# A change to a kernel

A Trainium2 kernel in raw Bass. Each change is traced through the code before it is run; then its result is given, and at the end why.

## The inputs

From the reference program:

~~~python
kernel_name = 'mk_recurrent_d1_jaxref_r4_6749d9'
~~~

The reference program's inputs, by name, type and shape:

~~~text
L0_attn_x: float32 [8, 512, 512]
L0_attn_Wq: float32 [512, 512]
L0_attn_bq: float32 [512]
L0_attn_Wk: float32 [512, 512]
L0_attn_bk: float32 [512]
L0_attn_Wv: float32 [512, 512]
L0_attn_bv: float32 [512]
L0_attn_Wo: float32 [512, 512]
L0_attn_bo: float32 [512]
L0_ffn_SU_ug: float32 [512]
L0_ffn_SU_dp: float32 [2048]
L0_ffn_Wscale_ug: float32 [4096]
L0_ffn_Wscale_dp: float32 [512]
L0_ffn_W_up: float32 [2048, 512]
L0_ffn_W_gate: float32 [2048, 512]
L0_ffn_W_down: float32 [512, 2048]
~~~

## The kernel

This version passes the check below. Parts that the changes do not touch are left out, as marked.

~~~python
from contextlib import ExitStack
import concourse.bass as bass
from concourse import mybir
F32 = mybir.dt.float32
F16 = mybir.dt.float16
BF16 = mybir.dt.bfloat16
I32 = mybir.dt.int32
ALU = mybir.AluOpType
ACT = mybir.ActivationFunctionType
AX_X = mybir.AxisListType.X
REDUCE_MAX = bass.bass_isa.ReduceOp.max
P = 128
CHUNKS, T, D = 8, 512, 512
F = 2048
HEAD_DIM = D // 16
KB = D // P
TB = T // P
NI = F // P
EPS = 1e-5
PAIRS = CHUNKS // 2
FP = NI // 2
QKV_GROUPS = 6
GROUPS = QKV_GROUPS + 2 * FP
LOADS = GROUPS + 2 * (KB + 1)
RING = (1, 2, 3, 4, 0)
X_SCALE = 256.0
TOP, TOP_SUM = 14, 12
TINY, TINY_ROOT = 27, 77
TINY_SQUARE = 2.0 ** -100
EXPONENT = 0x7F800000
ROOT_BITS = 127 << 22
INVERSE_ROOT_BITS, NEWTON_STEPS = 0x5F3759DF, 3
MARGIN = 1.02
BK, BV, BQ, SU_UG, SU_DP, WS_GATE, WS_UP = 0, 4, 8, 12, 16, 32, 48
VECS = 64
K, V, Q, O = range(4)
IS_GATE, IS_UP = 3, 4
GATE, UP = 0, 1
HI, LO = 0, 1
B11, B21, B22, T1, T2, T3, T4 = range(7)
B12 = T1
PLAIN_B = ((B11, B12), (B21, B22))
S1, S2, S3, S4, A11, A12, A22 = range(7)
PRODUCTS = ((A11, B11), (S2, T2), (S3, T3), (S1, T1), (A12, B21), (S4, B22), (A22, T4))
FIRST_BLOCKS = ((0, B12), (0, B22), (1, B12), (1, B22), (0, B11), (0, B21), (1, B11), (1, B21))
FIRST_CHUNKS = (1, 0)
FIRST_TOKENS = {B11: 0, B21: 1, B12: 2, B22: 3}
ROW_OF, CHUNK_OF = (1, 0, 0, 1), (1, 0, 1, 0)
TILE_OF = tuple(2 * r + c for r, c in zip(ROW_OF, CHUNK_OF))
SEED_TILE, W_TILE, U_TILE, FIRST_TILE = 1, 2, 3, 0
PLAIN_BANKS = (1, 2, 3, 0)
FOLD_BANK, DOWN_FOLD_BANK, NORM_BANK = (4, 5), (6, 7), 7
D_BANK = (7, 0, 1, 2)
R_BANK = (3, 4, 5, 6)
QUADS = (0, 2, 1, 3)
DOWN_FROM, DOWN_EVERY = 20, 16
SCALE_DOWN_AT, FOLD_DOWN_AT, TAKE_DOWN_AT = 4, (7, 9, 11, 13), (9, 11, 13, 14)
DOWN_HIGH_AT, DOWN_LOW_AT = 14, 15
S_TILES = (2, 6, 10) + tuple(4 * g + 1 for g in range(6, GROUPS))
S_EARLY = len(S_TILES)
S_OWN = 3
def kind_of(g):
    return g % 3 if g < QKV_GROUPS else IS_GATE + (g - QKV_GROUPS) % 2
ON_ACT = (K, Q, IS_GATE)
def tiles_before(p, g):
    return 4 * (p * sum(kind_of(j) in ON_ACT for j in range(GROUPS)) + sum(kind_of(j) in ON_ACT for j in range(g)))
def nth(p, g):
    return GROUPS * (p - 1) + g
def down_of(n):
    e, at = divmod(n - DOWN_FROM, DOWN_EVERY)
    return (e, at) if 0 <= e < KB else (None, None)
def slot_of(p, n):
    return RING[(LOADS * (p - 1) + n) % len(RING)]
def loads_into(p, n):
    return (4 if slot_of(p, n) in (3, 4) else 0) + (LOADS * (p - 1) + n) // len(RING) + 1
def build(nc, x, wk_t, wv_t, wq_t, wo_t, ug_t, down_t, vecs, rows, ident_in, hada_in, out):
    scr_g = nc.dram_tensor("scr_g", (GROUPS, P, 4096), F16, kind="Internal").ap()
    scr_f = nc.dram_tensor("scr_f", (2 * FP, P, 1024), F32, kind="Internal").ap()
    scr_d = nc.dram_tensor("scr_d", (KB, P, KB, 1024), F16, kind="Internal").ap()
    scr_o = nc.dram_tensor("scr_o", (P, 4096), F16, kind="Internal").ap()
    with ExitStack() as ctx_stack:
        def sb(name, shape, dt=F32):
            return ctx_stack.enter_context(nc.sbuf_tensor(name, shape, dt))
        def sem(name):
            return ctx_stack.enter_context(nc.semaphore(name))
# ... lines 86 to 103 left out
        def attn_unkept():
            return ring[:, 4, 0:2048].bitcast(BF16)
        def squares(i):
            return (s_f if i % 2 == 0 else gate_g)[:, :, :].rearrange("p a n -> p (a n)").bitcast(BF16)
        def stage(q):
            return (s_f if q % 4 < 2 else gate_g)[:, q % 2, :]
        amax = sb("amax", [P, 12])
        amax_all = sb("amax_all", [P, 12])
        M_SU, M_GATE, M_UP, M_COEF, M_DOWN = 4, 5, 6, 7, 8
# ... lines 113 to 133 left out
        bank = [ctx_stack.enter_context(nc.psum_tensor(f"bank{i}", [P, 512], F32)) for i in range(8)]
# ... lines 135 to 175 left out
        def half_slot(n):
            return ring[:, n // 2, 2048 * (n % 2):2048 * (n % 2) + 2048]
        def first_piece(n):
            return half_slot(n % 3).rearrange("p (s k r n) -> p s k r n", s=2, k=KB, r=2)
# ... lines 180 to 182 left out
        def weight_of(slot, s, b, kk):
            if b < A11:
                return ring[:, slot, 2048:4096].rearrange("p (s o k n) -> p s o k n", s=2, o=4, k=2)[:, s, b, kk, :]
            plain = ring[:, slot, 0:2048].rearrange("p (s k r n) -> p s k r n", s=2, k=KB, r=2)
            return plain[:, s, kk + (0 if b == A11 else 2), 1 if b == A22 else 0, :]
        def quad(slot):
            return ring[:, slot, :].rearrange("p (e k s n) -> p e k s n", e=KB, k=KB, s=2)
        def o_weight(slot):
            return ring[:, slot, :].rearrange("p (k s n) -> p k s n", k=KB, s=2)
        def raw_down(e):
            return ring[:, 3 + e % 2, :].bitcast(F32).rearrange("p (k n) -> p k n", k=NI)
        def free_tokens(b0, b1, dt):
            return xops[:, :, :, b0:b1, :].rearrange("p a s b n -> p (a s) (b n)").bitcast(dt)
        down_squares = free_tokens(T2, T3, BF16)
        fly_down = free_tokens(T3, T4 + 1, F32).rearrange("p r (k n) -> p r k n", k=KB)
        def made_down(e):
            return ring[:, 3 + e % 2, :].rearrange("p (k s n) -> p k s n", k=NI, s=2)
        def ctx_f(n):
            return ctx[:, n + 1, :]
        def ctx_s(n):
            return ctx[:, n, :].bitcast(F16).rearrange("p (s n) -> p s n", s=2)
        def tokens(c):
            return x[c, :, :].rearrange("(t p) d -> p t d", p=P)
        def attn_rows(w, fp):
            return w.rearrange("p k (r f n) -> p f k r n", r=2, f=2)[:, fp, :, :, :]
        def tile(g, j):
            return work[:, 4 * (g % 3) + j, :]
        def exp_tile(n):
            return work[:, 12 + n % 2, :]
        def plain_bank(g, j):
            return bank[PLAIN_BANKS[(4 * g + j) % len(PLAIN_BANKS)]]
        def wait_taken(eng, p, g, j):
            kind = kind_of(g)
            if kind in ON_ACT:
                eng.wait_ge(act_tiles, tiles_before(p, g) + j + 1)
            elif kind == V:
                eng.wait_ge(kv_made, 8 * p + 4 * (g // 3) + j + 1)
            else:
                eng.wait_ge(h_made, 32 * p + 4 * ((g - QKV_GROUPS) // 2) + j + 1)
# ... lines 222 to 235 left out
        def tile_in(eng, p, g, j):
            if p == 0:
                eng.wait_ge(plain_done, 4 * g + j + 1)
                return plain_bank(g, j)[:, :]
            eng.wait_ge(summed, 7 * nth(p, g) + (3, 5, 6, 7)[j])
            return tile(g, j)
        @block.sync
        def _(sp):
            def store_stage(q):
                n, k0 = QKV_GROUPS + q // 2, 0 if q % 2 else 2
                sp.wait_ge(stage_made, q + 1)
                dst = scr_f[n - QKV_GROUPS, :, 256 * k0:256 * k0 + 512]
                sp.dma_start(dst, stage(q)).then_inc(stage_stored[q % 4], 16)
            def store_piece(n):
                sp.wait_ge(piece_made, n + 1)
                sp.dma_start(scr_g[n, :, 0:2048], half_slot(n % 3)).then_inc(piece_stored[n % 3], 16)
            def load_down(e):
                if e == 1:
                    sp.wait_ge(attn_squared, 3)
                elif e >= 2:
                    sp.wait_ge(d_stored[e - 2], 16)
                sp.dma_start(raw_down(e), down_t[e, :, :, :]).then_inc(d_loaded[e], 16)
            def store_down(e):
                sp.wait_ge(d_made, e + 1)
                src = made_down(e).rearrange("p (q k) s n -> p q (k s n)", q=KB)
                sp.dma_start(scr_d[:, :, e, :].rearrange("q p n -> p q n"), src).then_inc(d_stored[e], 16)
            def load_first_quad(n):
                if n == 0:
                    for e in range(KB):
                        sp.wait_ge(d_stored[e], 16)
                elif n >= 2:
                    sp.wait_ge(quad_done, n - 1)
                src = scr_d[QUADS[n % KB], :, :, :].rearrange("p e n -> p (e n)")
                sp.dma_start(ring[:, 3 + n % 2, :], src).then_inc(slot_loaded[3 + n % 2], 16)
            def wait_used(p, n):
                cc, q = divmod(n - GROUPS, KB + 1)
                if n < GROUPS:
                    sp.wait_ge(product_done, 7 * nth(p, n) + 7)
                elif q < KB:
                    sp.wait_ge(quad_done, KB * (2 * p + cc) + q + 1)
                else:
                    sp.wait_ge(o_done, TB * (2 * p + cc + 1))
# ... lines 278 to 298 left out
            def load_x(p):
                sp.wait_ge(h_ready, 32 * p)
                for c in range(2):
                    sp.dma_start(x_ln[:, TB * c:TB * c + TB, :], tokens(2 * p + c)).then_inc(x_ln_loaded[c], 16)
            def load_res(c):
                for t in range(TB):
                    if c:
                        sp.wait_ge(out_stored[t], 16 * c)
                    else:
                        sp.wait_ge(o_made, 1)
                    sp.dma_start(x_res[:, t, :], x[c, t * P:(t + 1) * P, :]).then_inc(x_res_loaded[t], 16)
            def store(c):
                for t in range(TB):
                    sp.wait_ge(out_ready, 4 * c + t + 1)
                    sp.dma_start(out[c, t * P:(t + 1) * P, :], x_res[:, t, :]).then_inc(out_stored[t], 16)
# ... lines 314 to 355 left out
            for p in range(1, PAIRS):
                for n in range(LOADS):
                    load(p, n)
                    if n == len(RING) - 1:
                        store(2 * p - 1)
                        load_res(2 * p)
                    if n == GROUPS + 4 and p < PAIRS - 1:
                        load_x(p + 1)
                store(2 * p)
# ... lines 365 to 372 left out
            def rstd_of(p):
                pool.wait_ge(var_ready, p)
                pool.tensor_tensor(rstd[:, :], var_eps[:, :], minus_half[:, :], ALU.pow).then_inc(rstd_ready, 1)
            def all_max(a, b):
                return pool.partition_all_reduce(amax_all[:, a:b], amax[:, a:b], P, REDUCE_MAX)
            def ctx_max_of(p):
                pool.wait_ge(ctx_max_ready, p + 1)
                pool.partition_all_reduce(ctx_max_all[:, :], ctx_max[:, 8:9], P, REDUCE_MAX) \
                    .then_inc(ctx_max_all_ready, 1)
            def down_bound(e):
                pool.wait_ge(d_squared, e + 1)
                all_max(M_DOWN + e, M_DOWN + e + 1).then_inc(d_bounded, 1)
# ... lines 385 to 399 left out
            def store_sums(n):
                pool.wait_ge(s_made, n + 1)
                pool.dma_start(scr_g[n, :, 2048:4096], half_slot(5)).then_inc(s_stored, 16)
# ... lines 403 to 429 left out
        def _(act):
            def square_attn(m):
                act.wait_ge(attn_raw_loaded[m], 16)
                if m:
                    act.wait_ge(attn_squared, m)
                act.activation(attn_unkept(), raw_attn[m].rearrange("p a n -> p (a n)"), ACT.Square,
                               accum_out=amax[:, m:m + 1]).then_inc(attn_squared, 1)
            def first_x_high(a):
                kk, b = FIRST_BLOCKS[a]
                act.wait_ge(xp_done, 4 if a < 4 else 8)
                src = bank[(R_BANK if kk else D_BANK)[FIRST_TOKENS[b]]]
                act.activation(xops[:, kk, HI, b, :], src[:, :], ACT.Copy).then_inc(x_hi, 1)
# ... lines 442 to 455 left out
            def t_high(p, kk):
                n = 2 * p + kk
                act.wait_ge(t_made, 4 * (n - 2) + 4)
                act.activation(xops[:, kk, HI, T1:T4 + 1, :], t_sums, ACT.Copy).then_inc(x_hi, 1)
            def wait_half_slot(n):
                if n >= 3:
                    act.wait_ge(plain_done, 4 * n - 8)
                    act.wait_ge(piece_stored[n % 3], 16 * (n // 3))
            def attn_high(n):
                m = n % 3
                act.wait_ge(attn_scaled, m + 1)
                wait_half_slot(n)
                act.activation(first_piece(n)[:, HI, :, :, :], attn_rows(raw_attn[m], n // 3), ACT.Copy,
                               scale=s_attn[:, m:m + 1]).then_inc(attn_hi, 1)
            def square(i):
                act.wait_ge(ug_loaded[i], 16)
                if i >= 2:
                    act.wait_ge(normed, i - 1)
                act.activation(squares(i), raw_ug[:, i, :, :, :].rearrange("p m k n -> p (m k n)"), ACT.Square) \
                    .then_inc(squared, 1)
            def ug_high(n, second):
                q, k0 = 2 * (n - QKV_GROUPS) + second, 0 if second else 2
                act.wait_ge(fold_done, q + 1)
                if q < 4:
                    act.wait_ge(normed, FP)
                else:
                    act.wait_ge(stage_stored[q % 4], 16 * (q // 4))
                    act.wait_ge(piece_made, n - 1)
                if q == 0:
                    act.wait_ge(su_ready, 1)
                for k in range(2):
                    at, m = slice(256 * k, 256 * k + 256), (n - QKV_GROUPS) % 2
                    last = act.activation(stage(q)[:, at], bank[FOLD_BANK[q % 2]][:, at], ACT.Copy,
                                          scale=su_out[:, m, k0 + k:k0 + k + 1])
                last.then_inc(stage_made, 1)
                wait_half_slot(n)
                act.wait_ge(stage_made, q + 1)
                act.activation(first_piece(n)[:, HI, k0:k0 + 2, :, :].rearrange("p k r n -> p (k r n)"), stage(q),
                               ACT.Copy).then_inc(ug_hi, 1)
            def s_high(n):
                act.wait_ge(s_summed, n + 1)
                if n:
                    act.wait_ge(s_stored, 16 * n)
                src = s_sum.rearrange("p o k n -> p (o k n)")
                if n < QKV_GROUPS:
                    last = act.activation(s_out[:, HI, :], src, ACT.Copy, scale=s_attn[:, n % 3:n % 3 + 1])
                else:
                    last = act.activation(s_out[:, HI, :], src, ACT.Copy)
                last.then_inc(s_hi, 1)
            def square_down(e):
                act.wait_ge(d_loaded[e], 16)
                if e:
                    act.wait_ge(d_squared, e)
                act.activation(down_squares, raw_down(e).rearrange("p (r k) n -> p r (k n)", r=KB), ACT.Square,
                               accum_out=amax[:, M_DOWN + e:M_DOWN + e + 1]).then_inc(d_squared, 1)
            def down_high(e):
                for a in range(2):
                    act.wait_ge(d_scaled, 4 * e + 2 * a + 2)
                    if not a:
                        act.wait_ge(d_folded, 4 * e + 4)
                    act.activation(made_down(e)[:, 8 * a:8 * a + 8, HI, :].rearrange("p (r k) n -> p r k n", r=2),
                                   fly_down[:, 2 * a:2 * a + 2, :, :], ACT.Copy).then_inc(d_hi, 1)
            def o_high():
                act.wait_ge(o_scaled, 1)
                act.wait_ge(plain_done, 4 * GROUPS)
                act.wait_ge(piece_stored[0], 16 * 8)
                act.wait_ge(piece_stored[1], 16 * 7)
                act.activation(o_weight(0)[:, :, HI, :], raw_o, ACT.Copy, scale=s_attn[:, O:O + 1]).then_inc(o_hi, 1)
            def copy_p1(p, g):
                act.wait_ge(product_done, 7 * nth(p, g) + 1)
                wait_free(act, p, g, SEED_TILE)
                act.activation(tile(g, SEED_TILE), bank[0][:, :], ACT.Copy).then_inc(p1_copied, 1)
            def take_k_or_q(p, g, j):
                m, fp = g % 3, g // 3
                f = fp + 2 * ROW_OF[j]
                n = 16 * p + 8 * fp + (4 if m == Q else 0) + j
                b = BK if m == K else BQ
                src = tile_in(act, p, g, j)
                if n % 16 >= 2:
                    act.wait_ge(phi_made, n - 1)
                act.activation(exp_tile(n), src, ACT.Exp, bias=vec[:, b + f:b + f + 1], scale=i_attn[:, m:m + 1])
                if p == 0:
                    wait_free(act, p, g, j)
                act.activation(tile(g, j), src, ACT.Relu, bias=vec[:, b + f:b + f + 1], scale=i_attn[:, m:m + 1]) \
                    .then_inc(act_tiles, 1)
            def take_gate(p, g, j):
                if p == 0 and g == QKV_GROUPS:
                    act.wait_ge(coef_ready, 1)
                at = (g - QKV_GROUPS) // 2 + 8 * ROW_OF[j]
                src = tile_in(act, p, g, j)
                if p == 0:
                    wait_free(act, p, g, j)
                act.activation(tile(g, j), src, ACT.Silu, scale=gate_out[:, at:at + 1]).then_inc(act_tiles, 1)
            def hidden_high(p, g, j):
                i = (g - QKV_GROUPS) // 2
                act.wait_ge(h_made, 32 * p + 4 * i + j + 1)
                if p:
                    act.wait_ge(quad_done, 2 * KB * p)
                act.activation(h[:, i, TILE_OF[j], HI, :], tile(g, j), ACT.Copy).then_inc(h_hi, 1)
            def take(p, g, j):
                kind = kind_of(g)
                if kind in (K, Q):
                    take_k_or_q(p, g, j)
                elif kind == IS_GATE:
                    take_gate(p, g, j)
                elif kind == IS_UP:
                    hidden_high(p, g, j)
            def late_high(n):
                if n >= 0 and kind_of(n // 4) == IS_UP:
                    hidden_high(0, n // 4, n % 4)
            def first_group(g):
                for j in range(4):
                    e, at = down_of(4 * g + j)
                    after = down_of(4 * g + j + 3)
                    if kind_of(g) != IS_UP:
                        take(0, g, j)
                    late_high(4 * g + j - 2)
                    if g == 0 and j == 2:
                        square(2)
                    elif g == 1 or (g == 2 and j == 0):
                        square(3 + 4 * (g - 1) + j)
                    if j == 0 and g < 4:
                        attn_high(g + 2)
                    if j in (1, 3) and QKV_GROUPS <= g + 2 < GROUPS:
                        ug_high(g + 2, j // 2)
                    if after[1] == 0:
                        square_down(after[0])
                    if at == DOWN_HIGH_AT:
                        down_high(e)
                    if 4 * g + j - 1 in S_TILES:
                        s_high(S_TILES.index(4 * g + j - 1))
            def group(p, g):
                if g:
                    take(p, g - 1, 2)
                copy_p1(p, g)
                if g:
                    take(p, g - 1, 3)
                take(p, g, 0)
                take(p, g, 1)
            def silu_outs(c):
                for t in range(TB):
                    act.wait_ge(z_ready, 4 * c + t + 1)
                    act.activation(gate_g[:, t % 2, :], gate_g[:, t % 2, :], ACT.Silu).then_inc(gate_ready, 1)
            square_attn(K)
            attn_high(0)
            for a in range(8):
                first_x_high(a)
            square_attn(V)
            square_attn(Q)
            attn_high(1)
            square(0)
            square(1)
            act.wait_ge(vec_loaded, 16)
            for g in range(GROUPS):
                first_group(g)
            late_high(4 * GROUPS - 2)
            late_high(4 * GROUPS - 1)
            s_high(S_EARLY)
            o_high()
            s_high(S_EARLY + 1)
            silu_outs(0)
            x_high(1, 0)
            t_high(1, 0)
            s_high(S_EARLY + 2)
            x_high(1, 1)
            t_high(1, 1)
            silu_outs(1)
            for p in range(1, PAIRS):
                for g in range(GROUPS):
                    group(p, g)
                take(p, GROUPS - 1, 2)
                take(p, GROUPS - 1, 3)
                if p < PAIRS - 1:
                    x_high(p + 1, 0)
                    t_high(p + 1, 0)
                silu_outs(2 * p)
                if p < PAIRS - 1:
                    x_high(p + 1, 1)
                    t_high(p + 1, 1)
                silu_outs(2 * p + 1)
        @block.vector
        def _(dve):
            class Chain:
                def __init__(self, counter):
                    self.counter, self.n = counter, 0
                def after(self, ins):
                    self.n += 1
                    ins.then_inc(self.counter, 1)
                    dve.wait_ge(self.counter, self.n)
            prep = Chain(prep_step)
            def pow2(src, factor, scale, inverse, top=TOP, least=TINY):
                t = pw[:, 0:src.free_size()]
                prep.after(dve.tensor_scalar(t, src, factor, None, ALU.mult))
                prep.after(dve.tensor_scalar(t.bitcast(I32), t.bitcast(I32), EXPONENT, None, ALU.bitwise_and))
                prep.after(dve.tensor_scalar(inverse.bitcast(I32), t.bitcast(I32), float(least << 23),
                                             -float(top << 23), ALU.max, ALU.add))
                prep.after(dve.tensor_scalar(scale.bitcast(I32), inverse.bitcast(I32), -1.0,
                                             float(254 << 23), ALU.mult, ALU.add))
            def root_scale(src, scale, inverse, top, least):
                t = pw[:, 0:src.free_size()]
                prep.after(dve.tensor_scalar(t, src, MARGIN * MARGIN, None, ALU.mult))
                prep.after(dve.tensor_scalar(t.bitcast(I32), t.bitcast(I32), 1, EXPONENT,
                                             ALU.logical_shift_right, ALU.bitwise_and))
                prep.after(dve.tensor_scalar(inverse.bitcast(I32), t.bitcast(I32), float((least - 64) << 23),
                                             float((64 - top) << 23), ALU.max, ALU.add))
                prep.after(dve.tensor_scalar(scale.bitcast(I32), inverse.bitcast(I32), -1.0,
                                             float(254 << 23), ALU.mult, ALU.add))
            def root(t):
                prep.after(dve.tensor_scalar(t.bitcast(I32), t.bitcast(I32), 1, None, ALU.logical_shift_right))
                prep.after(dve.tensor_scalar(t.bitcast(I32), t.bitcast(I32), float(ROOT_BITS), None, ALU.add))
            def absmax(dst, src):
                return dve.tensor_reduce(dst, src, AX_X, ALU.max, apply_absolute_value=True)
            def ln_stats(p):
                for t in [TB * c + t for c in (range(2) if p else FIRST_CHUNKS) for t in range(TB)]:
                    if p == 0:
                        dve.wait_ge(x_first_loaded[t], 16)
                    elif t % TB == 0:
                        dve.wait_ge(x_ln_loaded[t // TB], 16 * p)
                    last = dve.bn_stats(stats[:, t, :], x_ln[:, t, :])
                prep.after(last)
                for t in range(2 * TB):
                    last = dve.bn_aggr(mean_var[:, t, :], stats[:, t, :])
                prep.after(last)
                last = dve.tensor_scalar(var_eps[:, :], mean_var[:, :, 1], EPS, None, ALU.add)
                if p:
                    last.then_inc(var_ready, 1)
                else:
                    prep.after(last)
            def first_inverse_root():
                prep.after(dve.tensor_scalar(newton[:, :].bitcast(I32), var_eps[:, :].bitcast(I32), 1, None,
                                             ALU.logical_shift_right))
                prep.after(dve.tensor_scalar(rstd[:, :].bitcast(I32), newton[:, :].bitcast(I32), -1.0,
                                             float(INVERSE_ROOT_BITS), ALU.mult, ALU.add))
                for _ in range(NEWTON_STEPS):
                    prep.after(dve.scalar_tensor_tensor(newton[:, :], rstd[:, :], -0.5, rstd[:, :], ALU.mult, ALU.mult))
                    prep.after(dve.tensor_tensor(newton[:, :], newton[:, :], var_eps[:, :], ALU.mult))
                    prep.after(dve.scalar_tensor_tensor(rstd[:, :], newton[:, :], 1.5, rstd[:, :], ALU.add, ALU.mult))
            def scale_root():
                prep.after(dve.tensor_scalar(rstd[:, :], rstd[:, :], X_SCALE, None, ALU.mult))
            def normalise(t):
                dve.tensor_scalar(x_ln[:, t, :], x_ln[:, t, :], mean_var[:, t, 0:1], rstd[:, t:t + 1],
                                  ALU.subtract, ALU.mult).then_inc(xn_ready, 1)
            def normalise_pair(p):
                dve.wait_ge(rstd_ready, p)
                scale_root()
                for t in range(2 * TB):
                    normalise(t)
            def first_x_low(a):
                kk, b = FIRST_BLOCKS[a]
                src = bank[(R_BANK if kk else D_BANK)[FIRST_TOKENS[b]]]
                dve.wait_ge(x_hi, a + 1)
                last = dve.tensor_tensor(xops[:, kk, LO, b, :], src[:, :], xops[:, kk, HI, b, :], ALU.subtract)
                if a % 4 == 3:
                    last.then_inc(x_ready, 1)
# ... lines 710 to 728 left out
            def t_low(p, kk):
                n = 2 * p + kk
                dve.wait_ge(t_made, 4 * (n - 2) + 4)
                dve.wait_ge(x_hi, 4 * n + 4)
                for a in range(2):
                    b = T1 + 2 * a
                    last = dve.tensor_tensor(xops[:, kk, LO, b:b + 2, :], t_sums[:, 2 * a:2 * a + 2, :],
                                             xops[:, kk, HI, b:b + 2, :], ALU.subtract)
                last.then_inc(x_ready, 1)
# ... lines 738 to 752 left out
            def feature(p, g, j):
                n = 16 * p + 8 * (g // 3) + (4 if g % 3 == Q else 0) + j
                dve.wait_ge(act_tiles, tiles_before(p, g) + j + 1)
                dve.scalar_tensor_tensor(tile(g, j), exp_tile(n), 1.0, tile(g, j), ALU.min, ALU.add) \
                    .then_inc(phi_made, 1)
            def times_v(p, g, j):
                fp = g // 3
                f = fp + 2 * ROW_OF[j]
                dve.wait_ge(phi_made, 16 * p + 8 * fp + j + 1)
                src = tile_in(dve, p, g, j)
                if p == 0:
                    wait_free(dve, p, g, j)
                dve.scalar_tensor_tensor(tile(g, j), src, bv_in[:, f:f + 1], tile(g - 1, j), ALU.add, ALU.mult) \
                    .then_inc(kv_made, 1)
            def scan(p, g, j):
                dve.wait_ge(kv_made, 8 * p + 4 * (g // 3) + j + 1)
                dve.tensor_tensor_scan(tile(g, j), tile(g, j), tile(g, j), 0.0, ALU.add, ALU.bypass) \
                    .then_inc(scanned, 1)
            def context(p, g, j):
                fp = g // 3
                if p:
                    dve.wait_ge(o_done, 2 * TB * p)
                dve.wait_ge(phi_made, 16 * p + 8 * fp + 4 + j + 1)
                dve.wait_ge(scanned, 8 * p + 4 * fp + j + 1)
                dve.tensor_tensor(ctx_f(4 * fp + TILE_OF[j]), tile(g, j), tile(g - 1, j), ALU.mult) \
                    .then_inc(ctx_made, 1)
            def hidden(p, g, j):
                at = (g - QKV_GROUPS) // 2 + 8 * ROW_OF[j]
                dve.wait_ge(act_tiles, tiles_before(p, g - 1) + j + 1)
                src = tile_in(dve, p, g, j)
                if p == 0:
                    wait_free(dve, p, g, j)
                dve.scalar_tensor_tensor(tile(g, j), src, up_out[:, at:at + 1], tile(g - 1, j),
                                         ALU.mult, ALU.mult).then_inc(h_made, 1)
            def hidden_low(p, g, j):
                if kind_of(g) != IS_UP:
                    return
                i = (g - QKV_GROUPS) // 2
                at = h[:, i, TILE_OF[j], :, :]
                dve.wait_ge(h_hi, 32 * p + 4 * i + j + 1)
                dve.tensor_tensor(at[:, LO, :], tile(g, j), at[:, HI, :], ALU.subtract).then_inc(h_ready, 1)
            def use(p, g, j):
                kind = kind_of(g)
                if kind == K:
                    feature(p, g, j)
                elif kind == V:
                    times_v(p, g, j)
                    scan(p, g, j)
                elif kind == Q:
                    feature(p, g, j)
                    context(p, g, j)
                elif kind == IS_UP:
                    hidden(p, g, j)
            def ctx_absmax(p):
                dve.wait_ge(ctx_made, 8 * p + 8)
                for n in range(8):
                    last = absmax(ctx_max[:, n:n + 1], ctx_f(n))
                prep.after(last)
                dve.tensor_reduce(ctx_max[:, 8:9], ctx_max[:, 0:8], AX_X, ALU.max).then_inc(ctx_max_ready, 1)
            def ctx_scale(p):
                dve.wait_ge(ctx_max_all_ready, p + 1)
                pow2(ctx_max_all[:, 0:1], 1.0, s_c[:, :], i_c[:, :])
            def split_ctx(p, n):
                at = ctx_s(n)
                if n:
                    dve.wait_ge(ctx_split, 8 * p + n)
                prep.after(dve.tensor_scalar(at[:, HI, :], ctx_f(n), s_c[:, 0:1], None, ALU.mult))
                dve.scalar_tensor_tensor(at[:, LO, :], ctx_f(n), s_c[:, 0:1], at[:, HI, :],
                                         ALU.mult, ALU.subtract).then_inc(ctx_split, 1)
            def weight_scale(m):
                dve.wait_ge(attn_bounded, m + 1)
                root_scale(amax_all[:, m:m + 1], s_attn[:, m:m + 1], i_attn[:, m:m + 1], TOP_SUM, TINY_ROOT)
                prep.after(dve.tensor_scalar(i_attn[:, m:m + 1], i_attn[:, m:m + 1], 1.0 / X_SCALE, None, ALU.mult))
                if m == V:
                    dve.wait_ge(vec_loaded, 16)
                    prep.after(dve.tensor_scalar(bv_in[:, :], vec[:, BV:BV + KB], s_attn[:, V:V + 1], X_SCALE,
                                                 ALU.mult, ALU.mult))
                dve.sem_inc(attn_scaled, 1)
            def attn_low(n):
                m = n % 3
                at = first_piece(n)
                dve.wait_ge(attn_hi, n + 1)
                dve.scalar_tensor_tensor(at[:, LO, :, :, :], attn_rows(raw_attn[m], n // 3), s_attn[:, m:m + 1],
                                         at[:, HI, :, :, :], ALU.mult, ALU.subtract).then_inc(piece_made, 1)
            def ug_low(n, second):
                q, k0 = 2 * (n - QKV_GROUPS) + second, 0 if second else 2
                at = first_piece(n)[:, :, k0:k0 + 2, :, :].rearrange("p s k r n -> p s (k r n)")
                dve.wait_ge(ug_hi, q + 1)
                last = dve.tensor_tensor(at[:, LO, :], stage(q), at[:, HI, :], ALU.subtract)
                if second:
                    last.then_inc(piece_made, 1)
# ... lines 844 to 858 left out
            def s_low(n):
                src = s_sum.rearrange("p o k n -> p (o k n)")
                dve.wait_ge(s_hi, n + 1)
                if n < QKV_GROUPS:
                    m = n % 3
                    last = dve.scalar_tensor_tensor(s_out[:, LO, :], src, s_attn[:, m:m + 1], s_out[:, HI, :],
                                                    ALU.mult, ALU.subtract)
                else:
                    last = dve.tensor_tensor(s_out[:, LO, :], src, s_out[:, HI, :], ALU.subtract)
                last.then_inc(s_made, 1)
            def read_norms():
                dve.wait_ge(normed, FP)
                dve.tensor_scalar(norms[:, :], bank[NORM_BANK][:, 0:2 * NI], MARGIN, TINY_SQUARE,
                                  ALU.mult, ALU.max).then_inc(norms_read, 1)
                dve.wait_ge(norms_read, 1)
                root(norms[:, :])
                dve.wait_ge(vec_loaded, 16)
                prep.after(absmax(amax[:, M_SU:M_SU + 1], vec[:, SU_UG:SU_UG + KB]))
                dve.tensor_reduce(amax[:, M_GATE:M_UP + 1], norms[:, :].rearrange("p (m i) -> p m i", m=2),
                                  AX_X, ALU.max).then_inc(max_ready, 1)
            def scale_gate_up():
                dve.wait_ge(max_all_ready, 1)
                prep.after(dve.tensor_scalar(pw[:, 2:4], amax_all[:, M_GATE:M_UP + 1], amax_all[:, M_SU:M_SU + 1],
                                             None, ALU.mult))
                pow2(pw[:, 2:4], D ** 0.5, s_ug[:, :], i_ug[:, :], TOP_SUM)
                for m in range(2):
                    last = dve.tensor_scalar(su_out[:, m, :], vec[:, SU_UG:SU_UG + KB], s_ug[:, m:m + 1], None, ALU.mult)
                last.then_inc(su_ready, 1)
# ... lines 887 to 908 left out
                    else:
                        dve.wait_ge(piece_made, QKV_GROUPS)
                    a = raw.rearrange("p m (a two) n -> p (m a) two n", two=2)
                    d = mid.rearrange("p m (a two) n -> p (m a) two n", two=2)
                else:
                    a = mid.rearrange("p m (two b) n -> p m two (b n)", two=2)
                    d = raw.rearrange("p m (two b) n -> p m two (b n)", two=2)
                dve.tensor_tensor(d[:, :, 0, :], a[:, :, 0, :], a[:, :, 1, :], ALU.add)
                last = dve.tensor_tensor(d[:, :, 1, :], a[:, :, 0, :], a[:, :, 1, :], ALU.subtract)
                if level == 0:
                    prep.after(last)
                else:
                    last.then_inc(flown, 1)
            def fly_down_level(e, level):
                raw, mid = raw_down(e).rearrange("p (r k) n -> p r k n", r=KB), fly_down
                src, dst = (mid, raw) if level % 2 else (raw, mid)
                if level == 0:
                    dve.wait_ge(d_squared, e + 1)
                    if e:
                        dve.wait_ge(d_made, e)
                lows = (slice(0, KB, 2), slice(0, 2))[level % 2]
                highs = (slice(1, KB, 2), slice(2, KB))[level % 2]
                if level < 2:
                    low, high = (src[:, :, lows, :], src[:, :, highs, :])
                    to_low, to_high = (dst[:, :, lows, :], dst[:, :, highs, :])
                else:
                    low, high = (src[:, lows, :, :], src[:, highs, :, :])
                    to_low, to_high = (dst[:, lows, :, :], dst[:, highs, :, :])
                dve.tensor_tensor(to_low, low, high, ALU.add)
                last = dve.tensor_tensor(to_high, low, high, ALU.subtract)
                if level < 3:
                    prep.after(last)
                else:
                    last.then_inc(d_flown, 1)
            def scale_down(e):
                at = slice(e, e + 1)
                dve.wait_ge(max_all_ready, 2)
                dve.wait_ge(d_bounded, e + 1)
                dve.wait_ge(rows_loaded, 16)
                d_norm = amax_all[:, M_DOWN + e:M_DOWN + e + 1]
                prep.after(dve.tensor_scalar(d_norm, d_norm, MARGIN, TINY_SQUARE, ALU.mult, ALU.max))
                root(d_norm)
                prep.after(dve.tensor_tensor(pw[:, 4:5], amax_all[:, M_COEF:M_COEF + 1],
                                             d_norm, ALU.mult))
                pow2(pw[:, 4:5], (F * P) ** 0.5, s_d[:, at], i_d[:, at])
                prep.after(dve.tensor_scalar(coef_e[:, :], coef_down[:, :], s_d[:, at], None, ALU.mult))
                prep.after(dve.tensor_scalar(ws_row[:, e * P:(e + 1) * P], ws_row[:, e * P:(e + 1) * P], i_d[:, at],
                                             F ** -0.5, ALU.mult, ALU.mult))
            def take_down(e, j):
                dve.wait_ge(d_folded, 4 * e + j + 1)
                src = bank[DOWN_FOLD_BANK[j % 2]][:, :].rearrange("p (k n) -> p k n", k=KB)
                dve.tensor_tensor(fly_down[:, j, :, :], src,
                                  coef_e[:, KB * j:KB * j + KB].unsqueeze(2).to_broadcast([P, KB, P]),
                                  ALU.mult).then_inc(d_scaled, 1)
            def down_low(e):
                for a in range(2):
                    ks = slice(8 * a, 8 * a + 8)
                    dve.wait_ge(d_hi, 2 * e + a + 1)
                    dve.wait_ge(d_scaled, 4 * e + 2 * a + 2)
                    at = made_down(e)[:, ks, :, :].rearrange("p (r k) s n -> p r k s n", r=2)
                    last = dve.tensor_tensor(at[:, :, :, LO, :], fly_down[:, 2 * a:2 * a + 2, :, :],
                                             at[:, :, :, HI, :], ALU.subtract)
                last.then_inc(d_made, 1)
            def o_absmax():
                dve.wait_ge(attn_raw_loaded[O], 16)
                absmax(amax[:, O:O + 1], raw_o.rearrange("p a n -> p (a n)")).then_inc(o_max_ready, 1)
            def o_scale():
                dve.wait_ge(o_bounded, 1)
                pow2(amax_all[:, O:O + 1], 1.0, s_attn[:, O:O + 1], i_attn[:, O:O + 1])
                prep.after(dve.tensor_scalar(o_in[:, :], i_attn[:, O:O + 1], i_attn[:, V:V + 1], HEAD_DIM ** -0.5,
                                             ALU.mult, ALU.mult))
                dve.sem_inc(o_scaled, 1)
            def o_low():
                at = o_weight(0)
                dve.wait_ge(o_hi, 1)
                dve.scalar_tensor_tensor(at[:, :, LO, :], raw_o, s_attn[:, O:O + 1], at[:, :, HI, :],
                                         ALU.mult, ALU.subtract).then_inc(o_made, 1)
            def gate_argument(c, t):
                dve.wait_ge(quad_done, KB * c + KB)
                dve.tensor_tensor(gate_g[:, t % 2, :], bank[D_BANK[t]][:, :], ws_row, ALU.mult).then_inc(z_ready, 1)
            def out_scale():
                prep.after(dve.tensor_scalar(o_out[:, :], i_c[:, :], o_in[:, 0:1], None, ALU.mult))
            def gated(c, t):
                dve.wait_ge(o_done, 4 * c + t + 1)
                if t >= 2:
                    dve.wait_ge(out_ready, 4 * c + t - 1)
                dve.scalar_tensor_tensor(s_f[:, t % 2, :], bank[R_BANK[t]][:, :], o_out[:, 0:1], bo_row,
                                         ALU.mult, ALU.add).then_inc(o_read, 1)
                dve.wait_ge(o_read, 4 * c + t + 1)
                dve.wait_ge(gate_ready, 4 * c + t + 1)
                prep.after(dve.tensor_tensor(s_f[:, t % 2, :], s_f[:, t % 2, :], gate_g[:, t % 2, :], ALU.mult))
            def residual(c, t):
                dve.wait_ge(x_res_loaded[t], 16 * (c + 1))
                dve.tensor_tensor(x_res[:, t, :], x_res[:, t, :], s_f[:, t % 2, :], ALU.add).then_inc(out_ready, 1)
            def outputs(c):
                if c == 0:
                    for s in range(4):
                        dve.wait_ge(stage_stored[s], 16 * FP)
                gate_argument(c, 0)
                gate_argument(c, 1)
                gated(c, 0)
                gate_argument(c, 2)
                gated(c, 1)
                gate_argument(c, 3)
                residual(c, 0)
                residual(c, 1)
                for t in (2, 3):
                    gated(c, t)
                    residual(c, t)
            def first_weights(g, part):
                if part == 0 and g < 4:
                    attn_low(g + 2)
                if g == 2 and part == 3:
                    read_norms()
                if g == 3:
                    if part == 1:
                        fly_rows(0, 0)
                    elif part == 2:
                        fly_rows(0, 1)
                        scale_gate_up()
                    elif part == 3:
                        scale_hidden()
                if part == 0 and QKV_GROUPS <= g + 1 < GROUPS:
                    ug_low(g + 1, True)
                if part == 2 and QKV_GROUPS <= g + 2 < GROUPS:
                    ug_low(g + 2, False)
                if 4 <= g < 2 * FP + 2:
                    if g % 2 == 0 and part == 3:
                        fly_rows(g // 2 - 1, 0)
                    elif g % 2 and part == 0:
                        fly_rows(g // 2 - 1, 1)
                e, at = down_of(4 * g + part)
                if e is not None:
                    if at < 4:
                        fly_down_level(e, at)
                    elif at == SCALE_DOWN_AT:
                        scale_down(e)
                    elif at in TAKE_DOWN_AT:
                        take_down(e, TAKE_DOWN_AT.index(at))
                    elif at == DOWN_LOW_AT:
                        down_low(e)
                if 4 * g + part in S_TILES:
                    s_sums(S_TILES.index(4 * g + part))
                elif 4 * g + part - 2 in S_TILES:
                    s_low(S_TILES.index(4 * g + part - 2))
            def first_group(g):
                for j in range(4):
                    use(0, g, j)
                    if g:
                        hidden_low(0, g - 1, j)
                    first_weights(g, j)
            def group(p, g):
                if g:
                    add(p, g - 1, 6)
                    use(p, g - 1, 2)
                    hidden_low(p, g - 1, 1)
                add(p, g, 0)
                if g:
                    use(p, g - 1, 3)
                    hidden_low(p, g - 1, 2)
                add(p, g, 1)
                if g:
                    hidden_low(p, g - 1, 3)
                add(p, g, 2)
                add(p, g, 3)
                add(p, g, 4)
                use(p, g, 0)
                add(p, g, 5)
                use(p, g, 1)
                hidden_low(p, g, 0)
            def last_sums(p):
                add(p, GROUPS - 1, 6)
                use(p, GROUPS - 1, 2)
                hidden_low(p, GROUPS - 1, 1)
                use(p, GROUPS - 1, 3)
                hidden_low(p, GROUPS - 1, 2)
                hidden_low(p, GROUPS - 1, 3)
            dve.memset(ones[:, :], 1.0).then_inc(ones_set, 1)
            ln_stats(0)
            first_inverse_root()
            scale_root()
            for t in range(TB):
                normalise(TB * FIRST_CHUNKS[0] + t)
            weight_scale(K)
            for t in range(TB):
                normalise(TB * FIRST_CHUNKS[1] + t)
            attn_low(0)
            for a in range(8):
                first_x_low(a)
            weight_scale(V)
            attn_low(1)
            weight_scale(Q)
            for g in range(GROUPS):
                first_group(g)
            o_absmax()
            for j in range(4):
                hidden_low(0, GROUPS - 1, j)
            ctx_absmax(0)
            s_sums(S_EARLY)
            o_scale()
            ctx_scale(0)
            s_low(S_EARLY)
            for n in range(4):
                split_ctx(0, n)
            o_low()
            s_sums(S_EARLY + 1)
            for n in range(4, 8):
                split_ctx(0, n)
            s_low(S_EARLY + 1)
            out_scale()
            ln_stats(1)
            normalise_pair(1)
            outputs(0)
            s_sums(S_EARLY + 2)
            x_sums(1, 0)
            t_low(1, 0)
            s_low(S_EARLY + 2)
            x_sums(1, 1)
            t_low(1, 1)
            outputs(1)
            for p in range(1, PAIRS):
# ... lines 1130 to 1149 left out
        def _(pe):
            def plain_tile(g, j):
                at, r, c = first_piece(g), ROW_OF[j], CHUNK_OF[j]
                terms = [(kk, dh, s, xs) for kk in range(2) for dh in range(2) for s, xs in ((HI, HI), (HI, LO), (LO, HI))]
                for n, (kk, dh, s, xs) in enumerate(terms):
                    mm = pe.matmul(plain_bank(g, j)[:, :], at[:, s, 2 * dh + kk, r, :],
                                   xops[:, kk, xs, PLAIN_B[dh][c], :],
                                   start=(n == 0), stop=(n == len(terms) - 1))
                mm.then_inc(plain_done, 1)
            def wait_plain_bank(g, j):
                n = 4 * g + j - len(PLAIN_BANKS)
                if n >= 0:
                    wait_taken(pe, 0, n // 4, n % 4)
            def norm(i):
                pe.wait_ge(squared, i + 1)
                at_squares = squares(i).rearrange("p (m k r n) -> p m k r n", m=2, k=KB, r=2)
                if i == 0:
                    pe.wait_ge(ones_set, 1)
                for m in range(2):
                    for r in range(2):
                        at = m * NI + 8 * r + i
                        for k in range(KB):
                            mm = pe.matmul(bank[NORM_BANK][:, at:at + 1], at_squares[:, m, k, r, :], ones[:, :],
                                           start=(k == 0), stop=(k == KB - 1))
                mm.then_inc(normed, 1)
            def fold(n, second):
                i, m = divmod(n - QKV_GROUPS, 2)
                q, k0 = 2 * (n - QKV_GROUPS) + second, 0 if second else 2
                pe.wait_ge(flown, i + 1)
                if q == 0:
                    pe.wait_ge(hada_loaded, 16)
                    pe.wait_ge(x_ready, 2)
                elif q >= 2:
                    pe.wait_ge(stage_made, q - 1)
                pe.matmul(bank[FOLD_BANK[q % 2]][:, :], hada[:, :],
                          raw_ug[:, i, m, k0:k0 + 2, :].rearrange("p k n -> p (k n)"),
                          start=True, stop=True).then_inc(fold_done, 1)
            def fold_down(e, j):
                if j == 0:
                    pe.wait_ge(d_flown, e + 1)
                if e or j >= 2:
                    pe.wait_ge(d_scaled, 4 * e + j - 1)
                elif j:
                    pe.wait_ge(norms_read, 1)
                pe.matmul(bank[DOWN_FOLD_BANK[j % 2]][:, :], hada[:, :],
                          raw_down(e)[:, KB * j:KB * j + KB, :].rearrange("p k n -> p (k n)"),
                          start=True, stop=True).then_inc(d_folded, 1)
            def first_group(g):
                pe.wait_ge(piece_made, g + 1)
                for j in range(4):
                    if g == 0 and j < 2:
                        pe.wait_ge(x_ready, j + 1)
                    wait_plain_bank(g, j)
                    plain_tile(g, j)
                    n = 4 * g + j - (2 if g == 0 else 3)
                    if (2 if g else 0) <= n < FP:
                        norm(n)
                    if QKV_GROUPS <= g + 2 < GROUPS and j in (0, 2):
                        fold(g + 2, j // 2)
                    e, at = down_of(4 * g + j)
                    if at in FOLD_DOWN_AT:
                        fold_down(e, FOLD_DOWN_AT.index(at))
            def wait_bank(p, g, n):
                if g == 0:
                    if n < 3:
                        pe.wait_ge(z_ready, 8 * p - 4 + n + 2)
                    else:
                        pe.wait_ge(o_read, 8 * p - 4 + n - 2)
                elif n == 0:
                    pe.wait_ge(p1_copied, nth(p, g))
                else:
                    pe.wait_ge(summed, 7 * nth(p, g - 1) + (1, 2, 4, 5, 6, 7)[n - 1])
            def group(p, g):
                slot = slot_of(p, g)
                pe.wait_ge(slot_loaded[slot], 16 * loads_into(p, g))
                if g == 0:
                    pe.wait_ge(x_ready, 2 * p + 2)
                for n, (b, c) in enumerate(PRODUCTS):
                    wait_bank(p, g, n)
                    terms = [(kk, s, xs) for kk in range(2) for s, xs in ((HI, HI), (HI, LO), (LO, HI))]
                    for a, (kk, s, xs) in enumerate(terms):
                        mm = pe.matmul(bank[n][:, :], weight_of(slot, s, b, kk), xops[:, kk, xs, c, :],
                                       start=(a == 0), stop=(a == 5))
                    mm.then_inc(product_done, 1)
            def first_transposes():
                for a, c in enumerate(FIRST_CHUNKS):
                    for t in range(TB):
                        pe.wait_ge(xn_ready, TB * a + t + 1)
                        for k in range(KB):
                            dh, kk = divmod(k, 2)
                            to = bank[(R_BANK if kk else D_BANK)[2 * c + dh]]
                            mm = pe.transpose(to[:, t * P:(t + 1) * P], x_ln[:, TB * c + t, k * P:(k + 1) * P],
                                              ident[:, :])
                            if t == TB - 1:
                                mm.then_inc(xp_done, 1)
            def transposes(p, kk):
                if p == 1 and kk:
                    pe.wait_ge(x_read, 1)
                if kk == 0:
# ... lines 1249 to 1271 left out
            def down_quad(c, a):
# ... lines 1273 to 1280 left out
                for ts in ((0, 1), (2, 3)) if a == 0 else (range(TB),):
                    for b in range(KB):
# ... lines 1283 to 1287 left out
                        for t in ts:
                            if a == 0 and b == 0:
                                wait_down_bank(c, t)
                            cols = slice(t * P, (t + 1) * P)
                            for n, (s, ws) in enumerate(((HI, HI), (HI, LO), (LO, HI))):
                                mm = pe.matmul(bank[D_BANK[t]][:, :], at[:, s, cols], w[:, :, ws, :],
                                               start=(a == 0 and b == 0 and n == 0),
                                               stop=(a == KB - 1 and b == KB - 1 and n == 2))
                mm.then_inc(quad_done, 1)
            def out_product(c, t):
# ... lines 1298 to 1300 left out
                if t == 0:
# ... lines 1302 to 1304 left out
                    else:
                        pe.wait_ge(slot_loaded[slot], 16 * loads_into(p, n))
                    if p == 0 and cc == 0:
                        wait_taken(pe, 0, GROUPS - 1, PLAIN_BANKS.index(R_BANK[0]))
                        pe.wait_ge(stage_made, 4 * FP)
# ... lines 1310 to 1313 left out
                    elif cc == 0:
                        pe.wait_ge(summed, 7 * nth(PAIRS, 0))
                if p == PAIRS - 1 and cc:
                    pe.wait_ge(o_read, 4 * c - 4 + t + 1)
                cols = slice(t * P, (t + 1) * P)
# ... lines 1319 to 1328 left out
            for p in range(PAIRS):
# ... lines 1330 to 1334 left out
                for a in range(KB):
                    down_quad(2 * p, a)
                    if a == 2 and 0 < p < PAIRS - 1:
                        transposes(p + 1, 0)
                for t in range(TB):
                    out_product(2 * p, t)
                for a in range(KB):
                    down_quad(2 * p + 1, a)
                    if a == 0 and p < PAIRS - 1:
                        transposes(p + 1, 1 if p else 0)
                    if a == 2 and p == 0:
                        transposes(1, 1)
                for t in range(TB):
                    out_product(2 * p + 1, t)
def kernel(**inputs):
    import numpy as np
    import concourse.bacc as bacc
    from concourse.bass_utils import run_bass_kernel_spmd
    def part(name):
        return np.asarray(inputs[name])
    def by_partition(v):
        return np.asarray(v).reshape(-1, P).T
    def rows_of(w):
        return w.T.reshape(KB, P, D).transpose(1, 0, 2)
    def pairs_of(w):
        return w.reshape(2, FP, P, KB, P).transpose(1, 4, 3, 0, 2).reshape(FP, P, KB, 2 * P)
    hadamard = np.ones((1, 1), np.float32)
    while hadamard.shape[0] < P:
        hadamard = np.block([[hadamard, hadamard], [hadamard, -hadamard]])
    ws_ug = part("L0_ffn_Wscale_ug")
    arrays = {
        "x": part("L0_attn_x"),
        "wk_t": rows_of(part("L0_attn_Wk")), "wv_t": rows_of(part("L0_attn_Wv")), "wq_t": rows_of(part("L0_attn_Wq")),
        "wo_t": rows_of(part("L0_attn_Wo")),
        "ug_t": np.stack([pairs_of(part("L0_ffn_W_gate")), pairs_of(part("L0_ffn_W_up"))], axis=2),
        "down_t": part("L0_ffn_W_down").reshape(KB, P, NI, P).transpose(0, 3, 2, 1),
        "vecs": np.concatenate([by_partition(v) for v in (
            part("L0_attn_bk"), part("L0_attn_bv"), part("L0_attn_bq"), part("L0_ffn_SU_ug"),
            part("L0_ffn_SU_dp"), ws_ug[F:], ws_ug[:F])], axis=1),
        "rows": np.stack([part("L0_attn_bo"), part("L0_ffn_Wscale_dp")]),
        "ident": np.eye(P, dtype=np.float32),
        "hadamard": hadamard,
# ... lines 1377 to 1379 left out
    args = [nc.dram_tensor(k, v.shape, mybir.dt.from_np(v.dtype), kind="ExternalInput").ap()
            for k, v in arrays.items()]
    args.append(nc.dram_tensor("out", (CHUNKS, T, D), F32, kind="ExternalOutput").ap())
# ... lines 1383 to 1386 left out
~~~

## The check

Each version is built for the chip and then run in the instruction-level simulator with its race detector on. The run must end, and the outputs must be finite and agree with the reference within bounds. A version can fail by a data race, a semaphore race, a deadlock, NaN or inf, wrong values, a read of memory that it has not written, or a refusal by the build. The simulator fills memory that was never written with NaN and refuses most reads of bytes that still belong to an earlier tile.

## Change 1, to the kernel above

~~~diff
--- before.py
+++ after.py
@@ -574,7 +574,7 @@
                         square(2)
                     elif g == 1 or (g == 2 and j == 0):
                         square(3 + 4 * (g - 1) + j)
-                    if j == 0 and g < 4:
+                    if j == (3 if g else 0) and g < 4:
                         attn_high(g + 2)
                     if j in (1, 3) and QKV_GROUPS <= g + 2 < GROUPS:
                         ug_high(g + 2, j // 2)
@@ -1016,7 +1016,7 @@
                     gated(c, t)
                     residual(c, t)
             def first_weights(g, part):
-                if part == 0 and g < 4:
+                if part == (3 if g else 0) and g < 4:
                     attn_low(g + 2)
                 if g == 2 and part == 3:
                     read_norms()
~~~

### Trace

1. The diff. Hunk 1 (ACT `first_group`): `attn_high(g + 2)` stays at j=0 for g=0 and moves to j=3 for g=1,2,3. It touches `first_piece(n)` HI halves in `half_slot(n % 3)`, `raw_attn`, and the semaphores `attn_scaled`, `plain_done`, `piece_stored`, `attn_hi`. Hunk 2 (DVE `first_weights`): `attn_low(g + 2)` moves the same way. It touches the LO halves, `attn_hi` and `piece_made`.

2. Which pieces move? `attn_high(0)`, `attn_high(1)` and `attn_low(0)`, `attn_low(1)` are issued before the groups, and n=2 stays at g=0, j=0. The moved ones are n=3 (g=1), n=4 (g=2) and n=5 (g=3), each now at part 3. All increments remain, so the final counts are unchanged: `attn_hi` 6, and `piece_made` 6 from attention.

3. Does ACT stall on the slot? `wait_half_slot(n)` asks for `plain_done` 4n-8: 4, 8, 12 for n=3,4,5, plus `piece_stored[n % 3]` 16. By j=3 of groups 1, 2 and 3, ACT has already taken, or is about to take, later tiles of group g itself. Group 0 is K, 1 is V, 2 is Q and 3 is K. The counts 4, 8 and 12 refer to groups 0, 1 and 2, which PE can finish without the moved pieces: PE group 2 needs `piece_made` 3, already given by n=2. That wait is no obstacle.

4. Does PE get its pieces? Its wait is `pe.wait_ge(piece_made, g + 1)`. PE group 3 needs 4, from n=3 at group 1 part 3. PE group 4 needs 5, from n=4 at group 2 part 3. PE group 5 needs 6, from n=5 at group 3 part 3. DVE's `use(0, 3, 3)` before the last is `feature`, which needs `act_tiles` for K tile 3 of group 3, and on PE that needs nothing beyond group 3. PE alone therefore closes no cycle.

5. Neighbours on ACT. At g=1, j=3, `square(6)` now precedes `attn_high(3)` and waits for `normed` 5. In PE group 1, j=3 gives n=4·1+3-3=4, so `norm(4)` is there and group 1 needs only `piece_made` 2. `square(7)` at g=2, j=0 needs `normed` 6, from `norm(5)` in PE group 2, which needs `piece_made` 3. Both are reachable. `s_high(1)` at g=1, j=3 comes after `attn_high(3)`; DVE issues `s_sums(1)` at tile 6, before its own `attn_low(3)` at tile 7, and `s_low(1)` at tile 8. No loop appears in the printed part.

6. Neighbours on DVE, other readers of `piece_made`. `fly_rows` holds `else:` / `dve.wait_ge(piece_made, QKV_GROUPS)`, that is, DVE waits for 6. Where is it called? At g=3: part 1 runs `fly_rows(0, 0)`, part 2 runs `fly_rows(0, 1)` and `scale_gate_up()`. Before the change `attn_low(5)` was at g=3 part 0, one part ahead of it.

7. Count of `piece_made` when DVE reaches g=3 part 1 in the new version: `attn_low(0)`, `attn_low(1)`, n=2 at g=0, n=3 at g=1, n=4 at g=2, which makes 5. The sixth is `attn_low(5)` at g=3 part 3, behind the wait on the same DVE queue. Can another instruction give the sixth? Only `attn_low` and `ug_low(n, True)` increment `piece_made` in the printed code. The first `ug_low(6, True)` comes at g=5 part 0 on DVE too. So nothing can release the wait.

8. Is the `else` arm the one taken for `fly_rows(0, 0)`? The condition above it is left out (part of `fly_rows`). The arm sits inside the branch that sets `a = raw`, `d = mid`, and the later `if level == 0` chains that half, so it is the level 0 branch. A wait for the attention pieces fits the first row set, when `mid` is first used; for later i it would add nothing, since those calls come at g=4 part 3 and after. The printed lines thus point to i=0, though the condition is unseen.

9. Consequence: DVE stops at 5 of 6. PE goes through group 4 at most as far as its taken banks allow, and would stop at `pe.wait_ge(piece_made, 6)` in group 5. ACT waits for `phi_made` or for later tiles. `piece_stored` for n=5 is never made either. The circle is one engine waiting for its own later instruction, whatever the schedule of the others.

10. Weighing: the slot reuse, `attn_hi` pairing and PE supply hold. The one fault is the DVE self-wait in `fly_rows(0, 0)`, certain on every schedule if the arm is the i=0 one. No data race is met earlier, since the moved writes keep their waits. The forecast is a deadlock.

Verdict before the run: it deadlocks (chance of passing: 4 in 100).

### Result

The version deadlocked.

~~~text
DeadlockException: Deadlock detected!
simulate(): machine quiescent with 9 timeline(s) still parked — deadlock:
  Core 0: DVE waits for an instruction of its own.
  Core 0: DVE is stuck at I-2620 (TensorTensor, kernel.py:916): piece_made (Sem175) is 5 and must be >= 6. DVE I-2643 (TensorScalarPtr, kernel.py:835) would add 1, but comes 14 instructions after this wait, on the same engine; 16 more instructions would add to it.
  Core 0: SP is stuck at I-89 (DMACopy, kernel.py:251): piece_made (Sem175) is 5 and must be >= 6. DVE I-2643 (TensorScalarPtr, kernel.py:835) would add 1, but comes 14 instructions after I-2620, where DVE is stuck; 16 more instructions would add to it.
  Core 0: PE is stuck at I-6823 (EventSemaphore, just before kernel.py:1184): flown (Sem170) is 0 and must be >= 1. DVE I-2626 (TensorTensor, kernel.py:917) would add 1, but comes 5 instructions after I-2620, where DVE is stuck; 7 more instructions would add to it.
  Core 0: PL is stuck at I-583 (PartitionAllReduce, kernel.py:377): max_ready (Sem166) is 1 and must be >= 2. DVE I-2670 (TensorReduce, kernel.py:667) would add 1, but comes 28 instructions after I-2620, where DVE is stuck.
  Core 0: ACT is stuck at I-855 (EventSemaphore, just before kernel.py:488): fold_done (Sem171) is 0 and must be >= 1. PE I-6824 (Matmult, kernel.py:1184) would add 1, but comes 1 instruction after I
~~~

## Trying a fix

Step 7 found this fault: DVE I-2620 waits for `piece_made` 6 at count 5, and I-2643, `attn_low(5)`, follows it on DVE. The `g == 3` case of the new conditions does it. Piece 5 must return to part 0; pieces 3 and 4 can stay at part 3.

~~~diff
--- before.py
+++ after.py
@@ -575,5 +575,5 @@
                     elif g == 1 or (g == 2 and j == 0):
                         square(3 + 4 * (g - 1) + j)
-                    if j == (3 if g else 0) and g < 4:
+                    if j == (3 if 0 < g < 3 else 0) and g < 4:
                         attn_high(g + 2)
                     if j in (1, 3) and QKV_GROUPS <= g + 2 < GROUPS:
@@ -1017,5 +1017,5 @@
                     residual(c, t)
             def first_weights(g, part):
-                if part == (3 if g else 0) and g < 4:
+                if part == (3 if 0 < g < 3 else 0) and g < 4:
                     attn_low(g + 2)
                 if g == 2 and part == 3:
~~~

DVE now issues `attn_low(5)` before `fly_rows(0, 0)`, so `piece_made` reaches 6. ACT issues `attn_high(5)` at the matching part, needing only `plain_done` 12 and the store of piece 2. Pieces 3 and 4 keep the later place and all their waits; their last readers, PE groups 3 and 4, come afterwards. The remaining risk is a left-out line, in the SP order or `s_sums`, that depended on their earlier place. That looks small. Chance of passing: 93 in 100.

The patched version passed the check.

The run confirms that piece 5 ahead of `fly_rows(0, 0)` meets the wait: a cure, which gives up piece 5's move; it was not run on a chip. "must return to part 0" is too strong: at part 1 `attn_low` also precedes `fly_rows`. "needing only" is false: `attn_high(5)` also waits for `attn_scaled` 3. PE groups are not the only "last readers": SP's `store_piece` reads pieces 3 and 4 too.

## Why change 1 failed

The deciding rule comes from the code and the message: an in-order queue cannot pass a wait whose missing increment stands behind it on the same queue. The Trainium skill gives VectorE a strict FIFO, so a chip would hang too (not run). Before the change, `attn_low(5)` at g=3 part 0 stood one part ahead of `fly_rows(0, 0)`, and that placement alone protected the wait.

The trace in hindsight. The forecast was right, with the right cause. Steps 6 and 7 decided it, and both hold.

Step 9 is false twice. "would stop at `pe.wait_ge(piece_made, 6)` in group 5": PE stops earlier, in group 4, where `fold(6, 0)` waits for `flown` 1 and finds 0. "ACT waits for `phi_made` or for later tiles": ACT waits for `fold_done` 1, in `ug_high`.

Step 8 inferred the unseen condition above the `else`. The blamed I-2620, waiting for 6 with `flown` still 0, settles that the arm is taken for row set 0. Step 3 is false for group 1, where it says that ACT takes "later tiles of group g itself": group 1 is V, and ACT's `take` has no arm for V. Its conclusion stands, since `plain_done` 4 needs only PE group 0. The patched version passed with pieces 3 and 4 still at part 3, which agrees with steps 3 to 5 on the supply of those two pieces.

To carry over. When a semaphore-incrementing step is moved later in one engine's program, list every wait on that semaphore on the same engine, helper functions included, and count the increments issued before each.
